# Softmax denominator inversion moved from the scalar engine to the vector engine in four column pieces, with a rebalanced schedule of score-maximum work

A Trainium2 kernel in raw Bass, reviewed for correctness before it was run.

## The reference

~~~python
import numpy as np
import jax
import jax.numpy as jnp
def _softmax(x, axis=-1):
    return jax.nn.softmax(x, axis=axis)
def _gelu(x):
    return jax.nn.gelu(x, approximate=True)
def _silu(x):
    return jax.nn.silu(x)
def _sigmoid(x):
    return jax.nn.sigmoid(x)
def _layernorm(x, axis=-1, eps=1e-05):
    m = jnp.mean(x, axis=axis, keepdims=True)
    v = jnp.var(x, axis=axis, keepdims=True)
    return (x - m) / jnp.sqrt(v + eps)
def _scatter_add(tgt, idx, src, axis=0):
    return tgt.at[idx].add(src)
def _segment_sum(src, seg, n):
    return jax.ops.segment_sum(src, seg, n)
kernel_name = 'mk_sandwich_d1_jaxref_r4_e963f2'
def setup_inputs(seed: int=0):
    np.random.seed(seed)
    _w = jnp.asarray
    def _L0_attn_setup():
        import jax, jax.numpy as jnp
        import numpy as np
        NUM_HEADS = 32
        HIDDEN = 512
        HEAD_DIM = HIDDEN // NUM_HEADS
        BATCH = 2
        SEQ = 512
        STD = 0.02
        def _split_heads(x):
            b, s, _ = x.shape
            return x.reshape(b, s, NUM_HEADS, HEAD_DIM).transpose(0, 2, 1, 3)
        key = jax.random.key(seed)
        ks = jax.random.split(key, 9)
        def w(k):
            return jax.random.normal(k, (HIDDEN, HIDDEN), dtype=jnp.float32) * STD
        return {'hidden_states': jax.random.normal(ks[0], (BATCH, SEQ, HIDDEN), dtype=jnp.float32), 'Wq': w(ks[1]), 'bq': jnp.zeros((HIDDEN,), jnp.float32), 'Wk': w(ks[2]), 'bk': jnp.zeros((HIDDEN,), jnp.float32), 'Wv': w(ks[3]), 'bv': jnp.zeros((HIDDEN,), jnp.float32), 'Wo': w(ks[4]), 'bo': jnp.zeros((HIDDEN,), jnp.float32)}
    _L0_attn_in = _L0_attn_setup()
    def _L0_ffn_setup():
        import jax, jax.numpy as jnp
        import numpy as np
        B, S, H, I = (1, 64, 512, 1536)
        def _quantized_matmul(x, w, scale):
            wq = w.astype(jnp.float8_e4m3fn).astype(x.dtype)
            y = jnp.einsum('bsi,io->bso', x, wq)
            return y * scale
        key = jax.random.key(seed)
        ks = jax.random.split(key, 7)
        return {'x': jax.random.normal(ks[0], (B, S, H), dtype=jnp.float32), 'gate_w': jax.random.normal(ks[1], (H, I), dtype=jnp.float32) * 0.02, 'up_w': jax.random.normal(ks[2], (H, I), dtype=jnp.float32) * 0.02, 'down_w': jax.random.normal(ks[3], (I, H), dtype=jnp.float32) * 0.02, 'gate_scale': jax.random.uniform(ks[4], (I,), dtype=jnp.float32, minval=0.5, maxval=1.5), 'up_scale': jax.random.uniform(ks[5], (I,), dtype=jnp.float32, minval=0.5, maxval=1.5), 'down_scale': jax.random.uniform(ks[6], (H,), dtype=jnp.float32, minval=0.5, maxval=1.5)}
    _L0_ffn_in = _L0_ffn_setup()
    _d = {'L0_attn_hidden_states': _L0_attn_in['hidden_states'], 'L0_attn_Wq': _L0_attn_in['Wq'], 'L0_attn_bq': _L0_attn_in['bq'], 'L0_attn_Wk': _L0_attn_in['Wk'], 'L0_attn_bk': _L0_attn_in['bk'], 'L0_attn_Wv': _L0_attn_in['Wv'], 'L0_attn_bv': _L0_attn_in['bv'], 'L0_attn_Wo': _L0_attn_in['Wo'], 'L0_attn_bo': _L0_attn_in['bo'], 'L0_ffn_gate_w': _L0_ffn_in['gate_w'], 'L0_ffn_up_w': _L0_ffn_in['up_w'], 'L0_ffn_down_w': _L0_ffn_in['down_w'], 'L0_ffn_gate_scale': _L0_ffn_in['gate_scale'], 'L0_ffn_up_scale': _L0_ffn_in['up_scale'], 'L0_ffn_down_scale': _L0_ffn_in['down_scale']}
    _x0 = _d['L0_attn_hidden_states']
    _d['L0_attn_hidden_states'] = jax.random.normal(jax.random.fold_in(jax.random.key(seed), 1), (8, 512, 512), dtype=_x0.dtype)
    del _x0
    return _d
def reference(L0_attn_hidden_states, L0_attn_Wq, L0_attn_bq, L0_attn_Wk, L0_attn_bk, L0_attn_Wv, L0_attn_bv, L0_attn_Wo, L0_attn_bo, L0_ffn_gate_w, L0_ffn_up_w, L0_ffn_down_w, L0_ffn_gate_scale, L0_ffn_up_scale, L0_ffn_down_scale):
    def _L0_attn_ref(hidden_states, Wq, bq, Wk, bk, Wv, bv, Wo, bo):
        import jax, jax.numpy as jnp
        import numpy as np
        NUM_HEADS = 32
        HIDDEN = 512
        HEAD_DIM = HIDDEN // NUM_HEADS
        BATCH = 2
        SEQ = 512
        STD = 0.02
        def _split_heads(x):
            b, s, _ = x.shape
            return x.reshape(b, s, NUM_HEADS, HEAD_DIM).transpose(0, 2, 1, 3)
        scale = 1.0 / jnp.sqrt(jnp.float32(HEAD_DIM))
        q = _split_heads(hidden_states @ Wq + bq)
        k = _split_heads(hidden_states @ Wk + bk)
        v = _split_heads(hidden_states @ Wv + bv)
        scores = jnp.einsum('bhqd,bhkd->bhqk', q, k) * scale
        probs = jax.nn.softmax(scores, axis=-1)
        ctx = jnp.einsum('bhqk,bhkd->bhqd', probs, v)
        b, h, s, d = ctx.shape
        ctx = ctx.transpose(0, 2, 1, 3).reshape(b, s, h * d)
        return ctx @ Wo + bo
    def _L0_ffn_ref(x, gate_w, up_w, down_w, gate_scale, up_scale, down_scale):
        import jax, jax.numpy as jnp
        import numpy as np
        B, S, H, I = (1, 64, 512, 1536)
        def _quantized_matmul(x, w, scale):
            wq = w.astype(jnp.float8_e4m3fn).astype(x.dtype)
            y = jnp.einsum('bsi,io->bso', x, wq)
            return y * scale
        gate = jax.nn.silu(_quantized_matmul(x, gate_w, gate_scale))
        up = _quantized_matmul(x, up_w, up_scale)
        fuse = gate * up
        return _quantized_matmul(fuse, down_w, down_scale)
    x = L0_attn_hidden_states
    x = x + _layernorm(_L0_attn_ref(_layernorm(x, axis=-1), L0_attn_Wq, L0_attn_bq, L0_attn_Wk, L0_attn_bk, L0_attn_Wv, L0_attn_bv, L0_attn_Wo, L0_attn_bo), axis=-1)
    x = x + _layernorm(_L0_ffn_ref(_layernorm(x, axis=-1), L0_ffn_gate_w, L0_ffn_up_w, L0_ffn_down_w, L0_ffn_gate_scale, L0_ffn_up_scale, L0_ffn_down_scale), axis=-1)
    return x
_drawn_inputs = setup_inputs
def setup_inputs(seed=0):
    import zlib
    import numpy as np
    out = dict(_drawn_inputs(seed))
    spreads = {'L0_attn_bq': (0.0, 0.8),
     'L0_attn_bk': (0.0, 0.8),
     'L0_attn_bv': (0.0, 0.1),
     'L0_attn_bo': (0.0, 0.1)}
    factors = {'L0_attn_Wq': 2.875, 'L0_attn_Wk': 2.825}
    for name, (base, spread) in spreads.items():
        noise = np.random.default_rng([zlib.crc32(name.encode()), seed]).standard_normal(out[name].shape)
        drawn = base * np.exp(spread * noise) if base else spread * noise
        out[name] = jnp.asarray(drawn.astype(out[name].dtype))
    for name, factor in factors.items():
        out[name] = (out[name] * factor).astype(out[name].dtype)
    return out
~~~

## The kernel before

This version passed the check below.

Parts that the change does not touch are left out, as marked.

~~~python
from contextlib import ExitStack
import concourse.bass as bass
from concourse import mybir
F32 = mybir.dt.float32
F32R = mybir.dt.float32r
F16 = mybir.dt.float16
BF16 = mybir.dt.bfloat16
I32 = mybir.dt.int32
ALU = mybir.AluOpType
ACT = mybir.ActivationFunctionType
AX = mybir.AxisListType
P = 128
NH = 32
D = 16
GH = 4
EPS = 1e-5
SETS = 4
FILL = 13 * 16
LEAD = 7
IDENT, STACKS_CLEAR, ONES, CONSTS = 2, 6, 7, 11
PRODUCTS = ((0, 0), (0, 1), (0, 2), (1, 0), (1, 1), (2, 0))
AGGR = 7
# ... lines 23 to 34 left out
def layer(nc, x, Wq, bq, Wk, bk, Wv, bv, Wo, bo, gate_w, up_w, down_w, gate_s, up_s, down_s, out):
    with ExitStack() as ctx:
        B, S, H = x.shape
        middle = nc.dram_tensor("middle_rows", [B + 1, S, H], F32, kind="Internal").ap()
        ident = ctx.enter_context(nc.sbuf_tensor("ident", [P, P], F32))
# ... lines 40 to 45 left out
def weight_rounding(nc, ctx, gate_w, up_w, down_w):
    H, I = gate_w.shape
    KC = H // P
    F = I // P
    QF = H // P
    RAW = 8
    sb = lambda name, shape, dt=F32: ctx.enter_context(nc.sbuf_tensor(name, shape, dt))
    sem = lambda name: ctx.enter_context(nc.semaphore(name))
# ... lines 54 to 69 left out
    for q in range(F // QF):
        cols = slice(q * H, q * H + H)
        for c in range(KC):
            jobs.append((gate_w[c * P:c * P + P, cols], gate_q[:, c, cols]))
            jobs.append((up_w[c * P:c * P + P, cols], up_q[:, c, cols]))
        gate_up_jobs[q] = len(jobs)
        for f in range(q * QF, q * QF + QF):
# ... lines 77 to 116 left out
def attention_pass(nc, ctx, block, ident, x, Wq, bq, Wk, bk, Wv, bv, Wo, bo, ffn_weights, middle):
    B, S, H = x.shape
    T = S // P
    KC = H // P
    G = NH // GH
    O = G // 2
    STEPS = G * T
    turns = ExitStack()
    sb = lambda name, shape, dt=F32: turns.enter_context(nc.sbuf_tensor(name, shape, dt))
    keep = lambda name, shape, dt=F32: ctx.enter_context(nc.sbuf_tensor(name, shape, dt, side="right"))
    ps = lambda name, shape: turns.enter_context(nc.psum_tensor(name, shape, F32))
    sem = lambda name: ctx.enter_context(nc.semaphore(name))
    w_h = {n: (keep if n == "o" else sb)(f"w{n}_high", [P, KC, H], F32R) for n in "qkvo"}
    w_l = {n: (keep if n == "o" else sb)(f"w{n}_low", [P, KC, H], F32R) for n in "qkvo"}
    b_qk = keep("bias_qk", [P, 2, O])
    bv_rows = sb("bias_v_rows", [P, H])
# ... lines 133 to 148 left out
    ctx_raw = keep("ctx_raw", [P, S])
    den = keep("denominators", [P, S])
    maxima = sb("maxima", [P, 2, GH * T])
    max_part = sb("max_parts", [GH * T, 2, 3, P], BF16)
# ... lines 153 to 179 left out
    qk_h = sem("qk_high_ready")
    qk_m = sem("qk_middle_ready")
    qk_l = sem("qk_low_ready")
    stack_in = [sem(f"stack_in{i}") for i in range(SETS)]
    max_step = sem("max_part_ready")
    max_ready = sem("max_parts_ready")
    m_in = [sem(f"max_rows_in{i}") for i in range(2)]
    st_full = sem("scores_full")
    p_full = sem("probs_ready")
    pv_done = sem("contexts_added")
    c0_out = sem("even_contexts_read")
    c1_out = sem("odd_contexts_read")
    den_sh = sem("denominators_shuffled")
    den_ln = sem("denominators_ln")
    den_rec = sem("denominators_inverted")
    c_h = sem("ctx_high_ready")
    c_norm = sem("ctx_normalised")
    c_l = sem("ctx_low_ready")
    yn_ready = sem("y_normalised")
    r_ready = sem("row_sum_ready")
    rows_out = sem("rows_out")
    PROBS0, PV0, ODD0, SHUF0, OUT0 = 2, 2, 1, 1, 16
    def unit(h):
        return [("t", h // GH - 1)] * (h % GH == 0 and h > 0) + [("s", h // GH, h % GH, qc) for qc in range(T)] * (h < NH)
    rot_items = [item for h in range(NH + 1) for item in unit(h)]
    rot_at = {item: i for i, item in enumerate(rot_items)}
    ROT = len(rot_items)
    assert ROT % 2 == 0
    rot_count = [5 if n in (6, 7, 12, 20, 28, 29, 30, 31, 19) else 3 if n in (24,) else 4 for n in range(STEPS)]
    assert sum(rot_count) == ROT
    def rot_step(n, last):
        lo = sum(len(unit(h)) for h in range(LEAD)) + sum(rot_count[:n])
        both = [(i, 0) for i in rot_items] + [(i, 1) for i in rot_items] * (not last)
        return both[lo:lo + rot_count[n]]
    ahead = [("x", t) for t in range(T)] + [("q", 0), ("k", 0), ("q", 1), ("k", 1), ("v", 0), ("v", 1), ("v", 2)]
    side_steps = {0: ("v", 3, 0, 2), 1: ("v", 3, 2, 4), 2: ("q", 2, 0, 2), 3: ("q", 2, 2, 4), 4: ("k", 2, 0, 4),
                  5: ("o", 0, 0, 4), 6: ("o", 1, 0, 4), 7: ("o", 2, 0, 4), 8: ("o", 3, 0, 4),
                  10: ("q", 3, 0, 2), 11: ("q", 3, 2, 4), 12: ("k", 3, 0, 4),
                  14: ("x", 0, 0, 4), 15: ("x", 1, 0, 4), 16: ("x", 2, 0, 4), 17: ("x", 3, 0, 4),
                  18: ("q", 0, 0, 2), 19: ("q", 0, 2, 4), 20: ("k", 0, 0, 4),
                  26: ("q", 1, 0, 2), 27: ("q", 1, 2, 4), 28: ("k", 1, 0, 4),
                  29: ("v", 0, 0, 4), 30: ("v", 1, 0, 4), 31: ("v", 2, 0, 4)}
    side_ends = {n: (what, i) for n, (what, i, _, last) in side_steps.items() if last == KC}
    side_items = ahead + [i for n, i in sorted(side_ends.items()) if i not in ahead]
    side_at = {item: i for i, item in enumerate(side_items)}
    SIDE = len(side_items)
    start = ([("w", "q")] + [("x", t) for t in range(T)] + [("w", "k"), ("q", 0), ("w", "v"), ("k", 0), ("w", "o")]
             + [("v", 0), ("v", 1), ("v", 2)]
             + [("r", h) for h in range(GH - 1)] + [("q", 1), ("k", 1)] + [("r", h) for h in range(GH - 1, LEAD)])
    start_at = {item: i for i, item in enumerate(item for item in start if item[0] not in "rw")}
    assert len(start_at) == len(ahead) and all(start_at[item] <= side_at[item] for item in ahead if item[0] == "v")
    def side_step(n, last):
        what, i, lo, hi = side_steps.get(n, (None, 0, 0, 0))
        return (None, 0, 0, 0) if last and of_next((what, i), n) else (what, i, lo, hi)
    def side_end(n, last):
        item = side_ends.get(n)
        return None if last and item and of_next(item, n) else item
    def of_next(item, n):
        return 1 if item in ahead and n >= 14 else 0
    fill_steps = {(4 * g - 11) % STEPS: g for g in range(G)}
    def filled(n, g):
        return (n * (G // SETS) + g // SETS + 1) * FILL
    def slots(g):
        s = g % SETS
        return slice(s * GH, s * GH + GH)
    turns.close()
    rounding = weight_rounding(nc, ctx, *ffn_weights)
    EARLY = 5
    BEFORE = EARLY + 4
    BESIDE = BEFORE + T
# ... lines 250 to 254 left out
    def _(sp):
        def load_weight(n, W, slot):
            dst = probs[:, slot]
            if n == "o":
                v = W.rearrange("(o e j d) n -> j e d o n", o=O, e=2, j=GH)
                for j in range(GH):
                    for e in range(2):
                        lo = 32 * j + D * e
                        sp.dma_start(dst[lo:lo + D, :, :], v[j, e]).then_inc(w_in[n], 16)
            else:
                sp.dma_start(dst, W.rearrange("(c p) n -> p c n", p=P)).then_inc(w_in[n], 16)
        def load_x(n):
# ... lines 267 to 270 left out
        for i, bias in enumerate((bq, bk)):
            v = bias.rearrange("(o g h d) -> g h d o", o=O, g=2, h=GH)
            for g in range(2):
                for h in range(GH):
                    rows = slice(64 * g + h, 64 * g + 64, GH)
                    sp.dma_start(b_qk[rows, i, :], v[g, h], allow_slow_non_contiguous=True).then_inc(b_in, 16)
        sp.dma_start(bv_rows[:], bv.partition_broadcast(P)).then_inc(b_in, 16)
# ... lines 278 to 282 left out
        def fill(n, g):
            half = slice(64 * (g % 2), 64 * (g % 2) + 64)
            sp.wait_ge(qk_l, (n * O + g // 2) * 2 + 2)
            sp.dma_start(q_st[96:99, slots(g), :], k_st[112:115, slots(g), :]).then_inc(stack_in[g % SETS], 16)
            for r, (qp, kp) in enumerate(PRODUCTS):
                rows = slice(D * r, D * r + D)
                sp.dma_start(q_st[rows, slots(g), :], qkT[half, qp, :]).then_inc(stack_in[g % SETS], 16)
                sp.dma_start(k_st[rows, slots(g), :], qkT[half, 3 + kp, :]).then_inc(stack_in[g % SETS], 16)
# ... lines 291 to 308 left out
        def turn(b, last):
            for n in range(STEPS):
                if n % T == 1:
                    rows = ((n // T + 1) // G, (n // T + 1) % G)
                    g = fill_steps[n]
                    if g % 2 == 0 and not (last and rows[0]):
                        max_rows(b + rows[0], rows[1])
                    if not (last and n >= 21):
                        sp.wait_ge(st_full, (b * STEPS + max(n - 1, 1)) * 2)
                        fill(b + (1 if n >= 21 else 0), g)
                    if g % 2:
                        max_rows(b + rows[0], rows[1])
# ... lines 321 to 331 left out
                if n == 22 and last:
# ... lines 333 to 337 left out
                    for i in range(min(BESIDE, rounding.RAW)):
                        rounding.load(sp, i)
                if n == 19 and not last:
                    sp.wait_ge(side_full, (b + 1) * SIDE + side_at[("x", T - 1)] + 1)
                    load_x(b + 2)
# ... lines 343 to 346 left out
        load_residual(B, 1)
        sp.wait_ge(pv_done, PV0 + B * STEPS)
        sp.wait_ge(rot_free, B * ROT)
        for i in range(rounding.RAW, BESIDE):
# ... lines 351 to 355 left out
                send_rows(B, t)
            sp.wait_ge(rows_out, OUT0 + (B + 1) * T * 16)
        shared.last_rows = last_rows
    @block.gpsimd
    def _(pool):
        def inverse_std(name, n):
            a = norms[name]
            pool.wait_ge(ln_step[name], (n + 1) * AGGR)
            pool.tensor_tensor(a["rstd"][:], a["varpe"][:], minus_half[:], ALU.pow).then_inc(ln_rstd[name], 1)
        pool.memset(ident[:], 0.0).then_inc(const_a, 1)
        pool.wait_ge(const_a, 1)
        pool.affine_select(out=ident[:], in_=ident[:], compare_op=ALU.not_equal, fill=1.0, base=0,
                           pattern=[[-1, P]], channel_multiplier=1).then_inc(const_a, 1)
        pool.memset(minus_half[:], -0.5).then_inc(const_a, 1)
        pool.wait_ge(const_a, 3)
        inverse_std("in", 0)
        pool.memset(q_st[:], 0.0).then_inc(const_a, 1)
        pool.memset(k_st[:], 0.0).then_inc(const_a, 1)
        pool.wait_ge(const_a, 5)
        pool.memset(k_st[96:99], -1.0).then_inc(const_a, 1)
        def project_low(n, what, o):
            i = (n * O + o) * 2 + "qk".index(what)
            part = 3 * "qk".index(what)
            pool.wait_ge(qk_m, i + 1)
            pool.tensor_tensor(qkT[:, part + 2, :], qk_rest[:], qkT[:, part + 1, :], ALU.subtract).then_inc(qk_l, 1)
        def normalise(k, o, last_use):
            if last_use is not None:
                pool.wait_ge(side_full, last_use)
            pool.wait_ge(den_rec, k + 1)
            pool.tensor_tensor(cT_h[:, o, :], ctx_raw[:], den[:], ALU.mult).then_inc(c_h, 1)
            pool.wait_ge(c_h, k + 1)
            pool.tensor_tensor(ctx_raw[:], ctx_raw[:], den[:], ALU.mult).then_inc(c_norm, 1)
            pool.wait_ge(c_norm, k + 1)
            pool.tensor_tensor(cT_l[:, o, :], ctx_raw[:], cT_h[:, o, :].bitcast(F32), ALU.subtract).then_inc(c_l, 1)
        def add_residual(n, t):
            pool.wait_ge(yn_ready, n * T + t + 1)
            pool.wait_ge(res_in[t % 2], (n * 2 + t // 2 + 1) * 16)
            pool.tensor_tensor(y[:, t, :], y[:, t, :], x_res[:, t % 2, :], ALU.add).then_inc(r_ready, 1)
        pool.wait_ge(const_a, STACKS_CLEAR)
        pool.memset(v_one[:], 1.0).then_inc(const_a, 1)
        for item in start:
            if item[0] in "qk":
                project_low(0, *item)
            if item == ("k", 0):
                pool.memset(cT_h[:].bitcast(F32), 0.0).then_inc(const_a, 1)
                pool.memset(cT_l[:].bitcast(F32), 0.0).then_inc(const_a, 1)
                pool.memset(ctx_raw[:], 0.0).then_inc(const_a, 1)
                pool.memset(den[:], 1.0).then_inc(const_a, 1)
        pool.wait_ge(const_a, CONSTS)
        def turn(b, last):
            for n in range(STEPS):
                if n == 1:
                    normalise(b * O, O - 1, None)
                if n % 8 == 1 and n > 1:
                    o = n // 8 - 1
                    normalise(b * O + 1 + o, o, b * SIDE + side_at[("o", T - 1)] + 1 if o == 0 else None)
                before = side_end(n - 1, last)
                if before and before[0] in "qk":
                    project_low(b + of_next(before, n - 1), *before)
                if n == 5 and not last:
                    inverse_std("in", b + 1)
                if n == 11:
                    inverse_std("out", b)
                if 13 <= n < 13 + T:
                    add_residual(b, n - 13)
                if last and n >= STEPS - EARLY:
                    rounding.take_magic(pool, n - (STEPS - EARLY))
        with pool.Fori(0, B - 1) as b:
            turn(b, False)
        turn(B - 1, True)
        normalise(B * O, O - 1, None)
        for i in range(EARLY, BESIDE):
            rounding.take_magic(pool, i)
        def last_residual():
            for t in range(T):
                add_residual(B, t)
        shared.last_inverse_std = lambda: inverse_std("out", B)
        shared.last_residual = last_residual
    @block.scalar
    def _(act):
        act.sem_inc(p_full, PROBS0)
        act.preload_act_table_set("natural_log_exp_and_others")
        def weight_high(n):
            i = "qkvo".index(n)
            if n == "q":
                act.wait_ge(q_scaled, 1)
            else:
                act.wait_ge(w_in[n], 128 if n == "o" else 16)
            for c in range(KC):
                src, dst = probs[:, i % 2, c, :], w_h[n][:, c, :]
                if n in "qk":
                    src = src.rearrange("p (a h d) -> p a d h", h=GH, d=D)
                    dst = dst.rearrange("p (a d h) -> p a d h", h=GH, d=D)
                act.copy(dst, src).then_inc(w_high, 1)
        def side_high(n, item, at):
            what, i = item
            if what not in "xqk":
                return
            act.wait_ge(side_full, at + 1)
            if what == "x":
                act.copy(xT_h[:, :, i * P:i * P + P], side[:].rearrange("p (c t) -> p c t", c=KC)).then_inc(xTh, 1)
                return
            for g in (2 * i - 2, 2 * i - 1):
                if g >= 0:
                    act.wait_ge(stack_in[g % SETS], filled(n, g))
                elif not (isinstance(n, int) and n == 0):
                    act.wait_ge(stack_in[g % SETS], filled(n - 1, g + G))
            part = 3 * "qk".index(what)
            act.activation(qkT[:, part, :], side[:], ACT.Identity, bias=b_qk[:, part // 3, i:i + 1]).then_inc(qk_h, 1)
        def side_middle(item, at):
            what, i = item
            if what in "qk":
                part = 3 * "qk".index(what)
                act.wait_ge(side_free, at + 1)
                act.copy(qkT[:, part + 1, :], qk_rest[:]).then_inc(qk_m, 1)
        def contexts_even(b, o):
            act.wait_ge(pv_done, PV0 + b * STEPS + (2 * o + 1) * T)
            act.wait_ge(c_l, b * O + o + 1)
            act.mul(ctx_raw[:], cps[:], half_mask[:, 0:1]).then_inc(c0_out, 1)
            act.mul(den[:], cps[:], half_mask[:, 1:2]).then_inc(c0_out, 1)
        def invert(k):
            act.wait_ge(den_sh, SHUF0 + k)
            act.activation(den[:], den[:], ACT.Ln).then_inc(den_ln, 1)
            act.wait_ge(den_ln, k + 1)
            act.activation(den[:], den[:], ACT.Exp, scale=-1.0).then_inc(den_rec, 1)
        for item in start:
            if item[0] == "w":
                weight_high(item[1])
                if item[1] == "k":
                    act.wait_ge(b_in, 16 * (4 * GH + 2))
                    act.mul(b_qk[:, 0, :], b_qk[:, 0, :], float(D) ** -0.5).then_inc(b_scaled, 1)
                    act.wait_ge(b_scaled, 1)
            elif item in start_at:
                side_high(0, item, start_at[item])
                side_middle(item, start_at[item])
        act.wait_ge(const_v, 1)
        act.wait_ge(const_a, CONSTS)
        def turn(b, last):
            for n in range(STEPS):
                g, c = divmod(n, T)
                before = side_end(n - 1, last)
                if before:
                    k = b + of_next(before, n - 1)
                    side_high(k, before, k * SIDE + side_at[before])
                if n == 1:
                    invert(b * O)
                if n % 8 == 2 and n > 2:
                    invert(b * O + n // 8)
                for u in range(2):
                    act.wait_ge(st_full, (b * STEPS + n) * 2 + u + 1)
                    act.wait_ge(pv_done, PV0 + b * STEPS + n - 1)
                    act.activation(probs[:, n % 2, 2 * u:2 * u + 2, :], work[:, 2 * u:2 * u + 2, :], ACT.Exp).then_inc(p_full, 1)
                if before:
                    side_middle(before, k * SIDE + side_at[before])
                if n % 8 == 4:
                    contexts_even(b, n // 8)
                if last and n >= STEPS - EARLY:
                    rounding.overflow(act, n - (STEPS - EARLY))
        with act.Fori(0, B - 1) as b:
            turn(b, False)
        turn(B - 1, True)
        invert(B * O)
        for i in range(EARLY, BESIDE):
            rounding.overflow(act, i)
    @block.vector
    def _(dve):
        dve.wait_ge(const_a, 2)
        dve.tensor_reduce(half_mask[:], ident[:].rearrange("p (j e d) -> p e j d", j=GH, e=2), AX.XY, ALU.add).then_inc(const_v, 1)
        dve.sem_inc(c1_out, ODD0)
        dve.sem_inc(den_sh, SHUF0)
        def weight_low(n):
            i = "qkvo".index(n)
            for c in range(KC):
                dve.wait_ge(w_high, i * KC + c + 1)
                src, high, dst = probs[:, i % 2, c, :], w_h[n][:, c, :].bitcast(F32), w_l[n][:, c, :]
                if n in "qk":
                    src = src.rearrange("p (a h d) -> p a d h", h=GH, d=D)
                    high, dst = (a.rearrange("p (a d h) -> p a d h", h=GH, d=D) for a in (high, dst))
                last = dve.tensor_tensor(dst, src, high, ALU.subtract)
            last.then_inc(w_split, 1)
        def stats(name, rows, t):
            dve.bn_stats(norms[name]["stats"][:, t, :], rows[:, t, :]).then_inc(ln_stat[name], 1)
        def moments(name, n):
            a = norms[name]
            aggregate(dve, n, T, H, a["stats"], a["mean"], a["spread"], a["varpe"], ln_stat[name], ln_step[name])
        def normalise(name, rows, done, n, t):
            if t == 0:
                dve.wait_ge(ln_rstd[name], n + 1)
            dve.tensor_scalar(rows[:, t, :], rows[:, t, :], norms[name]["mean"][:, t:t + 1],
                              norms[name]["rstd"][:, t:t + 1], ALU.subtract, ALU.mult).then_inc(done, 1)
        def take(n, item, b=None):
            what, i = item
            at = start_at[item] if b is None else n * SIDE + side_at[item]
            if what == "x":
                dve.wait_ge(xTh, n * T + i + 1)
                toks = slice(i * P, i * P + P)
                dve.tensor_tensor(xT_l[:, :, toks], side[:].rearrange("p (c t) -> p c t", c=KC),
                                  xT_h[:, :, toks].bitcast(F32), ALU.subtract).then_inc(side_free, 1)
            elif what == "v":
                dve.wait_ge(side_full, at + 1)
                if b is not None:
                    dve.wait_ge(pv_done, PV0 + n * STEPS + i - T + 1)
                for e in range(2):
                    dst = v_one[:, i].rearrange("p (a e j) w -> p e a j w", e=2, j=GH)[:, e, :, :, e * D:e * D + D]
                    src, bias = (a.rearrange("p (a e j d) -> p e a j d", e=2, j=GH, d=D)[:, e] for a in (side[:], bv_rows[:]))
                    dve.tensor_tensor(dst, src, bias, ALU.add).then_inc((v_half, side_free)[e], 1)
            elif what == "o":
                take_out(at, n, i)
            else:
                k = (n * O + i) * 2 + "qk".index(what)
                part = 3 * "qk".index(what)
                dve.wait_ge(qk_h, k + 1)
                if not (isinstance(k, int) and k == 0):
                    dve.wait_ge(qk_l, k)
                dve.scalar_tensor_tensor(qk_rest[:], side[:], b_qk[:, part // 3, i:i + 1], qkT[:, part, :],
                                         ALU.add, ALU.subtract).then_inc(side_free, 1)
        def take_out(at, n, t):
# ... lines 573 to 575 left out
        def reduce_maxima(n, item):
# ... lines 577 to 580 left out
                _, g, j, qc = item
                dve.tensor_reduce(maxima[:, g % 2, j * T + qc:j * T + qc + 1], bank[:], AX.X, ALU.max).then_inc(rot_free, 1)
                return
            g = item[1]
            k = n * G + g
            rows = bank[0:GH * T, 0:P]
            if g >= 2:
                dve.wait_ge(m_in[g % 2], (n * (G // 2) + g // 2) * 48)
            elif not (isinstance(n, int) and n == 0):
                dve.wait_ge(m_in[g % 2], (n * (G // 2)) * 48) if g == 0 else dve.wait_ge(m_in[0], (n * (G // 2) + 1) * 48)
            dve.tensor_copy(max_part[:, g % 2, 0, :], rows).then_inc(max_step, 1)
            dve.wait_ge(max_step, k * 2 + 1)
            dve.tensor_tensor(max_rest[:], rows, max_part[:, g % 2, 0, :], ALU.subtract).then_inc(rot_free, 1)
            dve.wait_ge(rot_free, at + 1)
            dve.tensor_copy(max_part[:, g % 2, 1, :], max_rest[:]).then_inc(max_step, 1)
            dve.wait_ge(max_step, k * 2 + 2)
            dve.tensor_tensor(max_part[:, g % 2, 2, :], max_rest[:], max_part[:, g % 2, 1, :], ALU.subtract).then_inc(max_ready, 1)
        def denominators_odd(b, o):
            k = b * O + o
            dve.wait_ge(pv_done, PV0 + b * STEPS + (2 * o + 2) * T)
            dve.wait_ge(c0_out, (k + 1) * 2)
            dve.scalar_tensor_tensor(den[:], cps[:], half_mask[:, 0:1], den[:], ALU.mult, ALU.add).then_inc(c1_out, 1)
        def contexts_odd(b, o):
            k = b * O + o
            dve.wait_ge(c1_out, ODD0 + k * 2 + 1)
            dve.scalar_tensor_tensor(ctx_raw[:], cps[:], half_mask[:, 1:2], ctx_raw[:], ALU.mult, ALU.add).then_inc(c1_out, 1)
        def shuffle():
            dve.stream_shuffle(den[:], den[:], [(i + D) % 32 for i in range(32)]).then_inc(den_sh, 1)
        dve.wait_ge(x_in, 16)
        for t in range(T):
            stats("in", x_rows, t)
        moments("in", 0)
        dve.wait_ge(w_in["q"], 16)
        dve.tensor_scalar(probs[:, 0], probs[:, 0], float(D) ** -0.5, None, ALU.mult).then_inc(q_scaled, 1)
        for t in range(T):
            normalise("in", x_rows, xn_ready, 0, t)
        dve.wait_ge(q_scaled, 1)
        for item in start:
            if item[0] == "r":
                for i in unit(item[1]):
                    reduce_maxima(0, i)
            elif item[0] == "w":
                weight_low(item[1])
            else:
                if item == ("q", 0):
                    dve.wait_ge(b_scaled, 1)
                if item == ("v", 0):
                    dve.wait_ge(const_a, ONES)
                take(0, item)
        dve.wait_ge(const_a, CONSTS)
        def turn(b, last):
            for n in range(STEPS):
                items = rot_step(n, last)
                for k, (item, later) in enumerate(items):
                    reduce_maxima(b + later, item)
                    before = side_end(n - 1, last)
                    if k == 0 and before:
                        take(b + of_next(before, n - 1), before, b)
                    if k == 1 and before and before[0] == "o":
                        dve.wait_ge(side_free, b * SIDE + side_at[before] + 1)
                        stats("out", y, before[1])
                    if n in (1, 2) and k in (1, 2) and not last:
                        t = 2 * (n - 1) + k - 1
                        if t == 0:
                            dve.wait_ge(x_in, (b + 2) * 16)
                        stats("in", x_rows, t)
                    if n == 3 and k == 1 and not last:
                        moments("in", b + 1)
                    if n in (6, 7) and k in (2, 3) and not last:
                        normalise("in", x_rows, xn_ready, b + 1, 2 * (n - 6) + k - 2)
                    if n == 10 and k == 1:
                        moments("out", b)
                    if n in (11, 12) and k in (1, 2):
                        normalise("out", y, yn_ready, b, 2 * (n - 11) + k - 1)
                    if n % 8 == 0 and n and k == 1:
                        denominators_odd(b, n // 8 - 1)
                    if n % 8 == 0 and n and k == len(items) - 1:
                        contexts_odd(b, n // 8 - 1)
                    if n % 8 == 1 and n > 1 and k == 0:
                        shuffle()
                if last and n >= STEPS - EARLY:
                    rounding.quantise(dve, n - (STEPS - EARLY))
            if not last:
                take(b + 1, ("v", 2), b)
            denominators_odd(b, O - 1)
            contexts_odd(b, O - 1)
            shuffle()
        with dve.Fori(0, B - 1) as b:
            turn(b, False)
        turn(B - 1, True)
        for i in range(EARLY, BEFORE):
            rounding.quantise(dve, i)
        for t in range(T):
            take_out(B * SIDE + t, B, t)
            dve.wait_ge(side_free, B * SIDE + t + 1)
            stats("out", y, t)
            rounding.quantise(dve, BEFORE + t)
        def last_normalise():
            for t in range(T):
                normalise("out", y, yn_ready, B, t)
        shared.last_moments = lambda: moments("out", B)
        shared.last_normalise = last_normalise
    @block.tensor
    def _(pe):
        pe.sem_inc(pv_done, PV0)
        pe.sem_inc(rows_out, OUT0)
        pe.wait_ge(const_a, IDENT)
        def product(out, left, right, first, last):
            for i, (a, c) in enumerate(((0, 0), (1, 0), (0, 1))):
                mm = pe.matmul(out, left[a], right[c], start=first and i == 0, stop=last and i == 2)
            return mm
        def side_piece(at, n, item, c):
            what, i = item
            if c == 0 and not (isinstance(at, int) and at == 0):
                pe.wait_ge(side_free, at)
            toks = slice(i * P, i * P + P)
            if what == "x":
                if c == 0:
                    pe.wait_ge(xn_ready, n * T + i + 1)
# ... lines 700 to 703 left out
            elif what == "v":
                mm = product(side[:], (xT_h[:, c, toks], xT_l[:, c, toks]),
                             (w_h["v"][:, c, :], w_l["v"][:, c, :]), c == 0, c == KC - 1)
            else:
                if c == 0:
                    pe.wait_ge(c_l, n * O + 1)
# ... lines 710 to 713 left out
        def rot_item(n, item):
            at = n * ROT + rot_at[item]
            bank = rot[rot_at[item] % 2]
            if not (isinstance(at, int) and at < 2):
                pe.wait_ge(rot_free, at - 1)
            if item[0] == "s":
# ... lines 720 to 723 left out
                mm = pe.matmul(bank[:], q_st[:, s, qc * P:qc * P + P], k_st[:, s, :], start=True, stop=True)
            else:
                pe.wait_ge(rot_free, at)
                mm = pe.transpose(bank[0:GH * T, 0:P], maxima[:, item[1] % 2, :], ident[:])
            mm.then_inc(rot_full, 1)
        def scores(b, n, u):
            g, c = divmod(n, T)
            pe.wait_ge(p_full, PROBS0 + (b * STEPS + n) * 2 + u - 1)
            if c == 0 and u == 0:
                pe.wait_ge(m_in[g % 2], (b * (G // 2) + g // 2 + 1) * 48)
# ... lines 734 to 737 left out
        def contexts(b, n):
            g, c = divmod(n, T)
            pe.wait_ge(p_full, PROBS0 + (b * STEPS + n + 1) * 2)
            if g == 0:
                pe.wait_ge(side_free, b * SIDE + side_at[("v", c)] + 1)
            if c == 0:
                pe.wait_ge(*((c0_out, (b * O + g // 2 + 1) * 2) if g % 2 else (c1_out, ODD0 + (b * O + g // 2) * 2)))
            for j in range(GH):
                mm = pe.matmul(cps[32 * j:32 * j + 32, :], v_one[:, c, GH * g + j, :],
# ... lines 747 to 759 left out
        def turn(b, last):
            for n in range(STEPS):
                items = rot_step(n, last)
                cut = [len(items) * k // 5 for k in range(5 + 1)]
# ... lines 764 to 784 left out
                piece(3)
            contexts(b, STEPS - 1)
        with pe.Fori(0, B - 1) as b:
            turn(b, False)
# ... lines 789 to 793 left out
def ffn_pass(nc, ctx, block, shared, ident, middle, gate_s, up_s, down_s, out):
    B, S, H = out.shape
    T = S // P
    KC = H // P
    rounding = shared.rounding
    gate_q, up_q, down_q = rounding.gate_q, rounding.up_q, rounding.down_q
    F = rounding.F
    XS = 1024.0
    QF = rounding.QF
    sb = lambda name, shape, dt=F32: ctx.enter_context(nc.sbuf_tensor(name, shape, dt))
    ps = lambda name, shape: ctx.enter_context(nc.psum_tensor(name, shape, F32))
    sem = lambda name: ctx.enter_context(nc.semaphore(name))
# ... lines 806 to 844 left out
    START = shared.rounded + 2
# ... lines 846 to 905 left out
    def _(act):
# ... lines 907 to 910 left out
        def batch(b, first):
            for f in range(F):
                k = b * F + f
                chunks = jobs_at(f) if first else ()
                for i in chunks[:-1]:
                    rounding.overflow(act, i)
                act.wait_ge(gu_full, k * 2 + 1)
                act.activation(gate[:, f % 2, :], ring[:, f % 2, 0, :], ACT.Silu, scale=gs[:, f:f + 1]).then_inc(silu, 1)
                for i in chunks[-1:]:
                    rounding.overflow(act, i)
                act.wait_ge(fused, k + 1)
                if not first or f >= 2:
                    act.wait_ge(down_done, k - 1)
                act.copy(fuse_h[:, f % 2, :], fuse[:, f % 2, :]).then_inc(fh, 1)
# ... lines 925 to 934 left out
    def _(dve):
# ... lines 936 to 958 left out
        def batch(b, first):
            for f in range(F):
# ... lines 961 to 978 left out
                dve.wait_ge(silu, k + 1)
                if not first or f >= 2:
                    dve.wait_ge(fl, k - 1)
                dve.scalar_tensor_tensor(fuse[:, f % 2, :], ring[:, f % 2, 1, :], us[:, f:f + 1], gate[:, f % 2, :],
                                         ALU.mult, ALU.mult).then_inc(fused, 1)
            x_low(b + 1)
            dve.wait_ge(down_done, (b + 1) * F)
            if not first:
                dve.wait_ge(rows_out, b * T * 16)
            for t in range(T):
# ... lines 989 to 1010 left out
    def _(pe):
        def transposes(n, half, first):
            if half == 0:
                pe.wait_ge(xn_ready, (n + 1) * T)
            if not first:
                pe.wait_ge(fused, n * F - 1 + half)
            for c in (2 * half, 2 * half + 1):
# ... lines 1018 to 1020 left out
        def gate_up(b, f, first):
# ... lines 1022 to 1028 left out
            for w, weight in enumerate((gate_q, up_q)):
                for c in range(KC):
                    for i, part in enumerate((xT_h, xT_l)):
                        mm = pe.matmul(ring[:, f % 2, w, :], weight[:, c, f * P:f * P + P], part[:, c, :],
                                       start=(c == 0 and i == 0), stop=(c == KC - 1 and i == 1))
                mm.then_inc(gu_full, 1)
        def down(b, f, first):
# ... lines 1036 to 1042 left out
            for t in range(T):
                toks = slice(t * P, t * P + P)
                for i, part in enumerate((fuse_h, fuse_l)):
                    mm = pe.matmul(acc[:, t, :], part[:, f % 2, toks], down_q[:, f, :],
                                   start=(f == 0 and i == 0), stop=(f == F - 1 and i == 1))
            mm.then_inc(down_done, 1)
# ... lines 1049 to 1062 left out
_INS = ['L0_attn_hidden_states', 'L0_attn_Wq', 'L0_attn_bq', 'L0_attn_Wk', 'L0_attn_bk', 'L0_attn_Wv', 'L0_attn_bv',
        'L0_attn_Wo', 'L0_attn_bo', 'L0_ffn_gate_w', 'L0_ffn_up_w', 'L0_ffn_down_w', 'L0_ffn_gate_scale',
        'L0_ffn_up_scale', 'L0_ffn_down_scale']
def kernel(**inputs):
# ... lines 1067 to 1071 left out
    for name in _INS:
        a = np.ascontiguousarray(inputs[name])
        arrays[f"in_{name}"] = a
        args.append(nc.dram_tensor(f"in_{name}", a.shape, mybir.dt.from_np(a.dtype), kind="ExternalInput").ap())
    shape = inputs[_INS[0]].shape
    out = nc.dram_tensor("out_rows", shape, F32, kind="ExternalOutput").ap()
# ... lines 1078 to 1081 left out
~~~

## The change

The change takes the inversion of the attention denominators off the scalar engine, where it was an `Ln` followed by an `Exp` with scale -1, and performs it with `dve.reciprocal` on the vector engine. Each 512-column inversion is cut into four 128-column pieces; inside the turns these are interleaved with the score-maximum reductions of two neighbouring steps. `den_rec` therefore counts T per context block, and the Pool engine normalises one step later. `rot_count` is rebalanced to make room for the new vector work, and the preload of the shared ln/exp table set is dropped.

~~~diff
--- before.py
+++ after.py
@@ -204,9 +204,9 @@
     rot_items = [item for h in range(NH + 1) for item in unit(h)]
     rot_at = {item: i for i, item in enumerate(rot_items)}
     ROT = len(rot_items)
     assert ROT % 2 == 0
-    rot_count = [5 if n in (6, 7, 12, 20, 28, 29, 30, 31, 19) else 3 if n in (24,) else 4 for n in range(STEPS)]
+    rot_count = [5 if n in (4, 5, 6, 7, 12, 19, 20, 28, 29, 30, 31) else 3 if n in (9, 24, 25) else 4 for n in range(STEPS)]
     assert sum(rot_count) == ROT
     def rot_step(n, last):
         lo = sum(len(unit(h)) for h in range(LEAD)) + sum(rot_count[:n])
         both = [(i, 0) for i in rot_items] + [(i, 1) for i in rot_items] * (not last)
@@ -380,9 +380,9 @@
             pool.tensor_tensor(qkT[:, part + 2, :], qk_rest[:], qkT[:, part + 1, :], ALU.subtract).then_inc(qk_l, 1)
         def normalise(k, o, last_use):
             if last_use is not None:
                 pool.wait_ge(side_full, last_use)
-            pool.wait_ge(den_rec, k + 1)
+            pool.wait_ge(den_rec, (k + 1) * T)
             pool.tensor_tensor(cT_h[:, o, :], ctx_raw[:], den[:], ALU.mult).then_inc(c_h, 1)
             pool.wait_ge(c_h, k + 1)
             pool.tensor_tensor(ctx_raw[:], ctx_raw[:], den[:], ALU.mult).then_inc(c_norm, 1)
             pool.wait_ge(c_norm, k + 1)
@@ -403,11 +403,11 @@
                 pool.memset(den[:], 1.0).then_inc(const_a, 1)
         pool.wait_ge(const_a, CONSTS)
         def turn(b, last):
             for n in range(STEPS):
-                if n == 1:
+                if n == 2:
                     normalise(b * O, O - 1, None)
-                if n % 8 == 1 and n > 1:
+                if n % 8 == 2 and n > 2:
                     o = n // 8 - 1
                     normalise(b * O + 1 + o, o, b * SIDE + side_at[("o", T - 1)] + 1 if o == 0 else None)
                 before = side_end(n - 1, last)
                 if before and before[0] in "qk":
@@ -433,9 +433,8 @@
         shared.last_residual = last_residual
     @block.scalar
     def _(act):
         act.sem_inc(p_full, PROBS0)
-        act.preload_act_table_set("natural_log_exp_and_others")
         def weight_high(n):
             i = "qkvo".index(n)
             if n == "q":
                 act.wait_ge(q_scaled, 1)
@@ -472,13 +471,8 @@
             act.wait_ge(pv_done, PV0 + b * STEPS + (2 * o + 1) * T)
             act.wait_ge(c_l, b * O + o + 1)
             act.mul(ctx_raw[:], cps[:], half_mask[:, 0:1]).then_inc(c0_out, 1)
             act.mul(den[:], cps[:], half_mask[:, 1:2]).then_inc(c0_out, 1)
-        def invert(k):
-            act.wait_ge(den_sh, SHUF0 + k)
-            act.activation(den[:], den[:], ACT.Ln).then_inc(den_ln, 1)
-            act.wait_ge(den_ln, k + 1)
-            act.activation(den[:], den[:], ACT.Exp, scale=-1.0).then_inc(den_rec, 1)
         for item in start:
             if item[0] == "w":
                 weight_high(item[1])
                 if item[1] == "k":
@@ -496,12 +490,8 @@
                 before = side_end(n - 1, last)
                 if before:
                     k = b + of_next(before, n - 1)
                     side_high(k, before, k * SIDE + side_at[before])
-                if n == 1:
-                    invert(b * O)
-                if n % 8 == 2 and n > 2:
-                    invert(b * O + n // 8)
                 for u in range(2):
                     act.wait_ge(st_full, (b * STEPS + n) * 2 + u + 1)
                     act.wait_ge(pv_done, PV0 + b * STEPS + n - 1)
                     act.activation(probs[:, n % 2, 2 * u:2 * u + 2, :], work[:, 2 * u:2 * u + 2, :], ACT.Exp).then_inc(p_full, 1)
@@ -513,9 +503,8 @@
                     rounding.overflow(act, n - (STEPS - EARLY))
         with act.Fori(0, B - 1) as b:
             turn(b, False)
         turn(B - 1, True)
-        invert(B * O)
         for i in range(EARLY, BESIDE):
             rounding.overflow(act, i)
     @block.vector
     def _(dve):
@@ -605,8 +594,13 @@
             dve.wait_ge(c1_out, ODD0 + k * 2 + 1)
             dve.scalar_tensor_tensor(ctx_raw[:], cps[:], half_mask[:, 1:2], ctx_raw[:], ALU.mult, ALU.add).then_inc(c1_out, 1)
         def shuffle():
             dve.stream_shuffle(den[:], den[:], [(i + D) % 32 for i in range(32)]).then_inc(den_sh, 1)
+        def invert(k, part):
+            if part == 0:
+                dve.wait_ge(den_sh, SHUF0 + k)
+            cols = slice(part * P, part * P + P)
+            dve.reciprocal(den[:, cols], den[:, cols]).then_inc(den_rec, 1)
         dve.wait_ge(x_in, 16)
         for t in range(T):
             stats("in", x_rows, t)
         moments("in", 0)
@@ -657,8 +651,14 @@
                     if n % 8 == 0 and n and k == len(items) - 1:
                         contexts_odd(b, n // 8 - 1)
                     if n % 8 == 1 and n > 1 and k == 0:
                         shuffle()
+                    if (n % 8 == 1 or n == 0) and (n > 0 or k == 0) and not (n == 1) and n % 8 == 1 and k in (1, 2):
+                        invert(b * O + n // 8, k - 1)
+                    if n % 8 == 2 and n > 2 and k in (1, 2):
+                        invert(b * O + n // 8, k + 1)
+                    if n in (0, 1) and k in (1, 2):
+                        invert(b * O, 2 * n + k - 1)
                 if last and n >= STEPS - EARLY:
                     rounding.quantise(dve, n - (STEPS - EARLY))
             if not last:
                 take(b + 1, ("v", 2), b)
@@ -667,8 +667,10 @@
             shuffle()
         with dve.Fori(0, B - 1) as b:
             turn(b, False)
         turn(B - 1, True)
+        for part in range(T):
+            invert(B * O, part)
         for i in range(EARLY, BEFORE):
             rounding.quantise(dve, i)
         for t in range(T):
             take_out(B * SIDE + t, B, t)
~~~

## The check

The check is the build for the chip, then a run in the instruction-level simulator with its race detector on. The run must end, and the outputs must be finite and agree with the reference within bounds. The ways it can end:

A. it passes
B. a data race: two accesses to the same memory (SBUF, PSUM or DRAM) that nothing orders, a PSUM bank conflict among them
C. a semaphore race: a wait that different increments can meet, or an increment or clear that is not ordered with a wait and can change what the wait sees
D. deadlock or hang: instructions wait on each other for ever, whether the build finds the cycle, the simulator stops, or the run times out
E. NaN or inf turns up in an output or on the way
F. wrong values: finite, but they differ from the reference by more than the check allows
G. a read of memory that was never written or still holds another tile's data, or an access out of bounds
H. the build refuses the kernel: no space, an operand or instruction that the hardware rules do not allow, or a check of the builder such as low-precision accumulation
I. the chip stops the program with an error

## The review, before the run

Constants: B=8, T=4, G=8, O=4, STEPS=32, and `rot_items` holds 32·4+8 = 136 entries. The new `rot_count` has 11 fives, 3 threes and 18 fours, which is 55+9+72 = 136, so the assert holds.

**Ordering on `den`.** `shuffle()` increments `den_sh`. Part 0 of `invert` waits on `SHUF0 + k`, and parts 1 to 3 follow it in DVE order on disjoint columns. Pool reads after `pool.wait_ge(den_rec, (k + 1) * T)`. ACT overwrites `den` in `contexts_even` only after `c_l`, and DVE adds to it only after `c0_out`. If all four parts are issued, nothing here races.

**Rebalanced rot items.** Items now run at most two places earlier.
- Group 4 starts at item 68, which moves from step 9 to step 8. Its fill is issued at n=5 after scores 0..3, so it does not depend on step 8.
- `t2` (item 50) and `t3` (item 67) come no later than the `max_rows` calls at n=5 and n=9 that need them.
- Groups 5, 6 and 7 stay in steps 13, 17 and 21.

No new cycle appears in this part.

**Increments of `den_rec` on an ordinary trip.** n=0 and n=1 with k=1,2 give parts 0..3 of `b*O`. n=9/10, 17/18 and 25/26 give four each. Steps 9 and 25 have three items, so k=2 exists. That makes 16 per trip, and after seven trips the count is 112. The Pool waits are met.

**The last turn.** This is the place that deserves the least trust, because the inverts sit inside `for k, (item, later) in enumerate(items)` and `items` shrinks when `last` is true. `rot_step` then builds `both` from the 136 items alone and slices from `lo = 29 + sum(rot_count[:n])`.
- n=24: lo = 29+102 = 131, three items. `denominators_odd` at k=1 and `contexts_odd` at k=2 both run.
- n=25: lo = 29+105 = 134, so only items 134 and 135 remain. `shuffle()` runs at k=0 and part 0 at k=1. There is no k=2, so part 1 is never issued.
- n=26: lo = 29+108 = 137, so `items` is empty. `if n % 8 == 2 and n > 2 and k in (1, 2)` is never reached, and parts 2 and 3 are never issued.

The last turn issues 4+4+4+1 = 13 inverts, so `den_rec` stops at 112+13 = 125. Pool at n=26 calls `normalise(b * O + 1 + o, ...)` with k = 28+1+2 = 31 and waits for 32·4 = 128.

The four `invert(B * O, part)` calls after the turn would lift the count to 129, but DVE cannot get there:
- `denominators_odd(b, O - 1)` waits for `c0_out` ≥ 64.
- That needs ACT's `contexts_even(7, 3)` at n=28, which waits for `c_l` ≥ 32.
- The 32nd `c_l` is the output of the blocked `normalise(31)`.
- PE also stops at `contexts` of group 7, on `c0_out` ≥ 64.
- Pool's `take_magic` calls from n=27 are behind the same wait.

Pool, ACT, DVE and PE form a closed cycle. The old code escaped it because ACT's `invert` did not depend on `items`.

**Other checks.**
- The other DVE conditions on k (n=6,7 with k up to 3; n=10,11,12) find enough items in both kinds of turn.
- `take` in the last turn is needed only after steps below 14, where items are plentiful.
- An in-place fp32 reciprocal of positive sums is sound numerically. The Trainium skill's "ScalarE: Activation LUTs" page recommends VectorE's reciprocal over the activation one and allows hundreds of ULP for exp.
- Dropping the preload should be harmless, since the same page says a load is placed before each activation that needs one.
- No new memory is allocated or read unwritten.

Chances: A 3%, B 2%, C 1%, D 91%, E 0.5%, F 1%, G 0.5%, H 1%, I 0%.

Forecast: D

## The result

The version deadlocked.

~~~text
DeadlockException: Deadlock detected!
simulate(): machine quiescent with 20 timeline(s) still parked — deadlock:
  core 0 I-1688: parked on SemWait { wait: SyncWait { sync_type: semaphore, id: 163, ant_name: Some("w_rounded_ready"), wait_mode: sem_ge_imm, wait_value: Some(1), wait_reg: None }, receive_overhead_ns: 8 }
  core 0 I-1690: parked on DeviceAcquire { device: Engine { engine: Activation, component: WAIT_STAGE }, role: OTHER, parts: DeviceParts { mask: 65535, mode: 0 } }
  core 0 I-3224: parked on SemWait { wait: SyncWait { sync_type: semaphore, id: 164, ant_name: Some("w_overflow_ready"), wait_mode: sem_ge_imm, wait_value: Some(1), wait_reg: None }, receive_overhead_ns: 7 }
  core 0 I-3226: parked on DeviceAcquire { device: Engine { engine: DVE, component: WAIT_STAGE }, role: OTHER, parts: DeviceParts { mask: 65535, mode: 0 } }
  core 0 I-5775: parked on DeviceAcquire { device: Engine { engine: PE, component: WAIT_STAGE }, role: OTHER, parts: DeviceParts { mask: 65535, mode: 0 } }
  core 0 I-5775: parked on SemWait { wait: SyncWait { sync_type: semaphore, id: 139, ant_name: Some("probs_ready"), wait_mode: sem_ge_imm, wait_value: Some(507), wait_reg: None }, receive_overhead_ns: 29 }
  core 0 I-5776: parked on DeviceAcquire { device: Engine { engine: PE, component: WAIT_STAGE }, role: OTHER, parts: DeviceParts { mask: 65535, mode: 0 } }
  core 0 I-5778: parked on DeviceAcquire { device: Engine { engine: PE, component: WAIT_STAGE }, role: OTHER, parts: DeviceParts { mask: 65535, mode: 0 } }
  core 0 I-5779: parked on DeviceAcquire { device: Engine { engine: PE, component: WAIT_STAGE }, role: OTHER, parts: DeviceParts { mask: 65535, mode: 0 } }
  core 0 I-5781: parked on DeviceAcquire { device: Engine { engine: PE, component: WAIT_STAGE }, role: OTHER, parts: DeviceParts { mask: 65535, mode: 0 } }
  core 0 I-580: parked on SemWait { wait: SyncWait { sync_type: semaphore, id: 140, ant_name: Some("contexts_added"), wait_mode: sem_ge_imm, wait_value: Some(258), wait_reg: None }, receive_overhead_ns: 0 }
  core 0 I-794: parked on SemWait { wait: SyncWait { sync_type: semaphore, id: 145, ant_name: Some("denominators_inverted"), wait_mode: sem_ge_imm, wait_value: Some(128), wait_reg: None }, receive_overhead_ns: 35 }
  core 0 I-796: parked on DeviceAcquire { device: Engine { engine: Pool, component: WAIT_STAGE }, role: OTHER, parts: DeviceParts { mask: 65535, mode: 0 } }
  core 0 I-798: parked on DeviceAcquire { device: Engine { engine: Pool, component: WAIT_STAGE }, role: OTHER, parts: DeviceParts { mask: 65535, mode: 0 } }
[cut]
~~~

## The repair

A later version passed the same check. Against the failing version:

~~~diff
--- before.py
+++ after.py
@@ -619,20 +619,22 @@
                 if item == ("q", 0):
                     dve.wait_ge(b_scaled, 1)
                 if item == ("v", 0):
                     dve.wait_ge(const_a, ONES)
                 take(0, item)
         dve.wait_ge(const_a, CONSTS)
         def turn(b, last):
             for n in range(STEPS):
                 items = rot_step(n, last)
-                for k, (item, later) in enumerate(items):
-                    reduce_maxima(b + later, item)
+                for k in range(max(len(items), T)):
+                    if k < len(items):
+                        item, later = items[k]
+                        reduce_maxima(b + later, item)
                     before = side_end(n - 1, last)
                     if k == 0 and before:
                         take(b + of_next(before, n - 1), before, b)
                     if k == 1 and before and before[0] == "o":
                         dve.wait_ge(side_free, b * SIDE + side_at[before] + 1)
                         stats("out", y, before[1])
                     if n in (1, 2) and k in (1, 2) and not last:
                         t = 2 * (n - 1) + k - 1
                         if t == 0:
@@ -642,28 +644,26 @@
                         moments("in", b + 1)
                     if n in (6, 7) and k in (2, 3) and not last:
                         normalise("in", x_rows, xn_ready, b + 1, 2 * (n - 6) + k - 2)
                     if n == 10 and k == 1:
                         moments("out", b)
                     if n in (11, 12) and k in (1, 2):
                         normalise("out", y, yn_ready, b, 2 * (n - 11) + k - 1)
                     if n % 8 == 0 and n and k == 1:
                         denominators_odd(b, n // 8 - 1)
-                    if n % 8 == 0 and n and k == len(items) - 1:
+                    if n % 8 == 0 and n and k == 3:
                         contexts_odd(b, n // 8 - 1)
                     if n % 8 == 1 and n > 1 and k == 0:
                         shuffle()
-                    if (n % 8 == 1 or n == 0) and (n > 0 or k == 0) and not (n == 1) and n % 8 == 1 and k in (1, 2):
-                        invert(b * O + n // 8, k - 1)
-                    if n % 8 == 2 and n > 2 and k in (1, 2):
-                        invert(b * O + n // 8, k + 1)
                     if n in (0, 1) and k in (1, 2):
                         invert(b * O, 2 * n + k - 1)
+                    if n > 8 and n % 8 in (1, 2) and k in (1, 2):
+                        invert(b * O + n // 8, 2 * (n % 8 - 1) + k - 1)
                 if last and n >= STEPS - EARLY:
                     rounding.quantise(dve, n - (STEPS - EARLY))
             if not last:
                 take(b + 1, ("v", 2), b)
             denominators_odd(b, O - 1)
             contexts_odd(b, O - 1)
             shuffle()
         with dve.Fori(0, B - 1) as b:
             turn(b, False)
~~~

## Which parts matter

Each of these was run through the same check:

- only the part of the repair at lines 628 to 629 (from `for k, (item, later) in enumerate(items):`) of the failing version: passed the check
- only the part of the repair at lines 651 to 651 (from `if n % 8 == 0 and n and k == len(items) - 1:`) of the failing version: failed with a data race ("RaceCondition: Single-core race (core 0) / READ(denominators) without proper synchronization with prior op WRITE(denominators) which is DVE instruction #266, but this READ is only synchronized with DVE instructions through #265. / Prior Instruction I-2640 : DVE TensorScalarPtr wait:S[even_contexts_read]>=R[DVE_tmp_2324] out=[dt.float32@denominators_set:[[512, 128], [1, 512]]] in=[dt.float32@contexts_set:[[512, 128], [1, 512]], dt.float32@half_mask_set:[[2, 128], [1, 1]], dt.float32@denominators_set:[[512, 128], [1, 512]]] op0=AluOpType.mult reverse0=Fals")
- only the part of the repair at lines 655 to 661 (from `if (n % 8 == 1 or n == 0) and (n > 0 or k == 0) and not (n == 1) and n`) of the failing version: deadlocked, as before

## Why

The fault is that the new `invert` calls sit inside `for k, (item, later) in enumerate(items):`, and `items` runs out before the last turn does. The work needed for the denominators therefore depended on how many score-maximum items a step happens to have.

With `last` true, `rot_step` slices only the 136 items, from `lo = 29 + sum(rot_count[:n])`:
- n=25: lo = 29+105 = 134, so two items. `shuffle()` runs at k=0 and part 0 at k=1. Part 1 needs k=2 and is never issued.
- n=26: lo = 29+108 = 137, so no items. Parts 2 and 3 are never issued.

Seven ordinary turns give 7·16 = 112 increments of `den_rec`. The last turn gives 4+4+4+1 = 13, so the count stops at 125.

The code order on each engine in the last turn (b=7):
- **Pool:** `normalise` at n=26 has k = 28+1+2 = 31 and waits for (31+1)·4 = 128. `rounding.take_magic(pool, 0)` follows at n=27.
- **ACT:** the Exps of n=27 come first, then `rounding.overflow(act, 0)` at the end of n=27, then the Exps of n=28.
- **DVE:** part 0 at n=25, nothing at n=26, then `rounding.quantise(dve, 0)` at the end of n=27. The `invert(B * O, part)` loop comes only after the turn.
- **PE:** `scores(7, 29, 0)` waits for 2+(224+29)·2+0-1 = 507 on `p_full`.

The message fits this order:
- Pool is parked on `denominators_inverted` at 128.
- ACT is parked on `w_rounded_ready` at 1, so its Exps of n=28 never run. `p_full` stays at 2+252·2 = 506.
- PE is parked on `probs_ready` at 507.
- DVE is parked on `w_overflow_ready` at 1.
- The wait on `contexts_added` at 258 is `sp.wait_ge(pv_done, PV0 + B * STEPS)`, which is 2+256. It is a consequence only.

So DVE waits for ACT, ACT for Pool, and Pool for DVE's missing reciprocals. The increments that would pass 128 lie behind DVE's own wait.

The bodies of `take_magic`, `overflow` and `quantise` are left out. That Pool raises `w_rounded_ready` and ACT raises `w_overflow_ready` is inferred from the names and the parked engines. The value 125 is counted from the code, not printed.

**The repair.** Lines 628 to 629 alone passed. `range(max(len(items), T))`, with `reduce_maxima` guarded by `k < len(items)`, gives every step k = 0..3. At n=25 and n=26 the conditions for k=1 and k=2 are then met, and the last turn issues all 16 parts. This is a cure: the missing reciprocals are computed, and no wait is loosened.

The rewrite of lines 655 to 661 does not touch the fault. The old and new conditions select the same steps (9, 17, 25 and 10, 18, 26) with the same part numbers, and that part alone deadlocked as before.

Line 651 is not needed either, and it depends on the new loop. With `enumerate(items)` kept, n=24 has three items, so `k == 3` never occurs and `contexts_odd` is skipped there. Its wait on `c1_out` ordered `denominators_odd`'s write of `den` before `shuffle()` at n=25. Without it the run reported a race on `denominators`. The reading instruction is cut from that message, but `shuffle()` is the next DVE read of `den` in the code.

The new `rot_count` is not the root. With the old counts, n=26 of the last turn also starts at 29+108 = 137 and is empty, so two parts would still be missing (not run).

## On a chip

Yes, a chip would hang too: three increments of `den_rec` are never issued, and no timing or checker setting can supply them. This rests on the code's counts and on the Trainium skill's "Debugging Trainium Hangs", which names unsatisfiable semaphore waits as a cause of kernel hangs.

## The review in hindsight

The forecast was right. The deciding step was to evaluate `rot_step` for the last turn instead of reading `rot_count`. It found two items at n=25 and none at n=26, counted 125 increments, and set them against the wait for 128 that the tool printed.

The way the cycle closes was not quite traced. The review wrote that DVE cannot reach the final inverts because "`denominators_odd(b, O - 1)` waits for `c0_out` ≥ 64", and that "PE also stops at `contexts` of group 7, on `c0_out` ≥ 64".

The tool shows earlier stops. ACT and DVE were parked on the rounding semaphores, and PE on `probs_ready` at 507, which is `scores(7, 29, 0)`.

The calls `rounding.overflow(act, n - (STEPS - EARLY))` and `rounding.quantise(dve, n - (STEPS - EARLY))` are visible and run at the end of n=27, before ACT's n=28 and before DVE's code after the loop. The review noted that `take_magic` was blocked but did not follow its two partners. The letter does not depend on this.

## What to carry to other kernels

When work is hung on the iterations of another job's list, compute that list's length for every step of every turn, above all in the peeled last one, where look-ahead work is dropped. Then, for each wait, count the increments that can be issued before it. When a line such as a "last iteration" test is changed together with its loop, check it against the shortest list too, because here, in the run with that line changed and the loop kept, a skipped call also removed the wait that ordered a later read.
